# A change to a kernel

A Trainium2 kernel in raw Bass. Each change is traced through the code before it is run; then its result is given, and at the end why.

## The inputs

From the reference program:

~~~python
kernel_name = 'mk_decoder_postln_d1_seqx_r4_ecc4c3'
~~~

The reference program's inputs, by name, type and shape:

~~~text
x: float32 [32, 256, 256]
ctx_1024: float32 [32, 120, 256]
fside_1xSxS2_0: float32 [1, 256, 120]
L0_attn_Wq: float32 [256, 256]
L0_attn_Wk: float32 [16, 256]
L0_attn_Wv: float32 [16, 256]
L0_xattn_W1: float32 [256, 256]
L0_xattn_b1: float32 [256]
L0_xattn_W2: float32 [256, 256]
L0_xattn_b2: float32 [256]
L0_ffn_Wg: float32 [8, 256]
L0_ffn_W1: float32 [8, 1024, 256]
L0_ffn_b1: float32 [8, 1024]
L0_ffn_Wo: float32 [256, 512]
L0_ffn_bo: float32 [256]
~~~

## The kernel

This version passes the check below. Parts that the changes do not touch are left out, as marked.

~~~python
from contextlib import ExitStack
import numpy as np
import concourse.bass as bass
from concourse import mybir
F32 = mybir.dt.float32
BF16 = mybir.dt.bfloat16
F32R = mybir.dt.float32r
U32 = mybir.dt.uint32
ALU = mybir.AluOpType
ACT = mybir.ActivationFunctionType
AX = mybir.AxisListType
P = 128
# ... lines 13 to 17 left out
class Step:
    def __init__(self, j, r):
        self.j, self.r = j, r
    def back(self, k):
        return Step(self.j, self.r - k)
    @property
    def fixed(self):
        return isinstance(self.j, int)
    @property
    def n(self):
        return 4 * self.j + self.r
    @property
    def half(self):
        return 2 * self.j + self.r // 2
    @property
    def s2(self):
        return self.r % 2
# ... lines 35 to 40 stand in the diff
    NH = 16
    DK = D // NH
    DC = D // P
    QC = S // P
    E = io["wg_t"].shape[1]
    UNITS = 16
    SELF_SCALE = DK ** -0.5
    CROSS_SCALE = D ** -0.5
    GROUP = 4 * SC
    NGROUP = B // 4
    STRIDE = dram["stride"]
    def sb(name, shape, dt=F32):
        return ctx.enter_context(nc.sbuf_tensor(name, shape, dt))
    def ps(name, shape, dt=F32):
        return ctx.enter_context(nc.psum_tensor(name, shape, dt))
# ... lines 56 to 62 stand in the diff
    wk = sb("wk", [P, DC, KROWS])
    wv = sb("wv", [P, DC, DK])
    kstack = sb("kstack", [P, 4, S], BF16)
    att = sb("att", [P, 2, QC, D])
    xres = sb("xres", [P, 2, QC, D])
    att_t = sb("att_t", [P, 2, 2 * S])
    vaug = sb("vaug", [P, 4, QC, 32])
# ... lines 70 to 76 stand in the diff
    with (nc.sbuf_tensor("w1", [P, DC, D], F32) as w1, nc.sbuf_tensor("w2t", [P, DC, D], F32) as w2t,
          nc.sbuf_tensor("wc", [P, DC, D], F32) as wc, nc.sbuf_tensor("gram", [P, DC, D], F32) as gram,
          nc.sbuf_tensor("ctx_t", [P, DC, 2, GROUP], F32) as ctx_t):
        pass
    PT = 8
    probs = sb("probs", [P, PT, 2 * S])
    xt = sb("xt", [P, 2, DC, S])
    qpart = sb("qpart", [P, 2, 3, DC, S], BF16)
# ... lines 85 to 125 left out
    x2 = sb("x2", [P, 2, QC, ROW])
# ... lines 127 to 130 left out
    topf = sb("topf", [P, 2, QC, 2])
    gneg = sb("gneg", [P, 2, QC])
    gexp = sb("gexp", [P, 2, QC, E])
# ... lines 134 to 138 left out
    before = sb("before", [P, P], BF16)
    all_ones = sb("all_ones", [P, P], BF16)
    place = sb("place", [P, 2, QC, E])
# ... lines 142 to 144 left out
    PART = 512
    with nc.sbuf_tensor("part_raw", [P, 2, PART], F32) as part_raw:
# ... lines 147 to 168 left out
    sm = {n: sem(n) for n in names}
    def wait(eng, name, value):
        if isinstance(value, int) and value <= 0:
            return
        eng.wait_ge(sm[name], value)
    def done(b, per=1, k=None):
        k = per if k is None else k
        return per * b.n + k
    def active(b):
        return not b.fixed or 0 <= b.n < B
    def clamp(b):
        return Step(0, B - 1) if b.fixed and b.n >= B else b
    def pipeline(eng, step):
        for n in range(B + 7):
            step(Step(0, n))
    def load_context_group(eng, g):
        name = "ctx_group_odd" if g % 2 else "ctx_group_even"
        eng.dma_start(ctx_t[:, :, g % 2, :],
# ... lines 187 to 195 stand in the diff
    def draining(t):
        return t.n > B
    def att_bank(t, g):
        return psS[:, g] if draining(t) else psA
    def context_group(t, u):
        places = [(0, UNITS)] * 2 + [(n, k) for n in (1, 2) for k in (3, 8, 13)]
        return [g for g in range(NGROUP) if t.fixed and (t.n, u) == places[g]]
    def sync(sp):
# ... lines 204 to 219 left out
        def load_experts(t):
# ... lines 221 to 223 left out
            if t.n == B + 1:
                wait(sp, "kv_projected", B)
                wait(sp, "q_stored", 16 * B)
                wait(sp, "q_split", 2 * B)
                wait(sp, "k_split", B)
                load_low(6)
                load_low(7)
            if t.n == B + 3:
                wait(sp, "pv_done", 4 * B)
# ... lines 233 to 236 left out
                wait(sp, "mask_ready", B)
                wait(sp, "y1_ready", B)
                wait(sp, "att_transposed", 2 * B)
                for e in range(E // 2):
                    sp.dma_start(dram["w1_hi"][:, dram["piece"](e)].bitcast(F32), dram["w1_hi_parts"][:, dram["piece"](e)]
                                 ).then_inc(dram["w1_loaded"], 16)
            if t.n == B + 4:
                H2 = dram["b1"].shape[1] // E
                wait(sp, "cross_scored", B)
                sp.dma_start(dram["bo"][:, :], io["bo"].unsqueeze(0).to_broadcast([P, D])
                             ).then_inc(dram["biases_loaded"], 16)
                wait(sp, "score_link", B)
                sp.dma_start(dram["wo_raw"][:, :, :], io["wo_t"].rearrange("(c p) d -> p c d", p=P)
                             ).then_inc(dram["wo_loaded"], 16)
# ... lines 251 to 253 left out
        def load_low(e):
# ... lines 255 to 257 left out
            sp.dma_start(dram["w1_lo"][:, dram["piece"](e)].bitcast(F32), dram["w1_lo_parts"][:, dram["piece"](e)]
                         ).then_inc(dram["w1_loaded"], 16)
# ... lines 260 to 266 left out
        def store_parts(t):
            for k in weight_parts(t.n):
                sp.wait_ge(dram["part_split"], k + 1)
                sp.dma_start(dram["w1_lo_parts"][:, k * PART:(k + 1) * PART], part_lo[:, k % 2].bitcast(F32)
                             ).then_inc(dram[f"lo_stored{k % 2}"], 16)
# ... lines 272 to 277 stand in the diff
                sp.dma_start(xt[:, b.s2], io["x_t"][bass.ds(b.n, 1)].rearrange("o (c p) s -> p (o c) s", p=P)
                             ).then_inc(sm[f"xt_loaded{b.s2}"], 16)
        def step(t):
            load_xt(t)
            load_parts(t)
            if t.fixed and t.n == 0:
                load_setup()
            b = t.back(7)
            if active(b):
                wait(sp, "comb_ready", done(b))
                rows = dram["sum"].rearrange("(b s) d -> b s d", s=S)[bass.ds(b.n, 1)]
                sp.dma_start(rows.rearrange("o (c p) d -> p (o c) d", p=P), x2[:, b.s2, :, 0:D + E]
                             ).then_inc(sm[f"x2_stored{b.s2}"], 16)
            b = t.back(3)
            if active(b):
                wait(sp, "y1_ready", done(b.back(2)))
                sp.dma_start(xres[:, b.s2], io["x"][bass.ds(b.n, 1)].rearrange("o (c p) d -> p (o c) d", p=P)
                             ).then_inc(sm[f"xres_loaded{b.s2}"], 16)
            b = t.back(4)
            if active(b):
                wait(sp, "cross_out", done(b.back(2)))
                sp.dma_start(ctxv[:, b.s2], io["context"][bass.ds(b.n, 1)].rearrange("o k d -> (o k) d")
                             ).then_inc(sm[f"ctxv_loaded{b.s2}"], 16)
            if active(t):
                wait(sp, "q1_cast", done(t))
                wait(sp, "q_split", done(t, 2))
                sp.dma_start(dram["q"][t.s2].rearrange("t (c p) s -> p t c s", p=P), qpart[:, t.s2]
                             ).then_inc(sm["q_stored"], 16)
            b = t.back(2)
            if active(b):
                wait(sp, "m_copied", done(b))
                sp.dma_start(qstack[KROWS:KROWS + MROWS, b.s4], mrows[:, b.s2]).then_inc(sm[f"m_stacked{b.s2}"], 16)
            b = t
            if active(b):
                wait(sp, "q_stored", done(b, 16))
                wait(sp, "scored", done(b.back(4), UNITS))
                for i, part in enumerate(QPART):
                    sp.dma_start(qstack[i * DK:(i + 1) * DK, b.s4],
# ... lines 316 to 321 stand in the diff
    def drained(sp):
        for s in range(2):
            sp.wait_ge(sm[f"x2_stored{s}"], 16 * (B // 2))
            sp.wait_ge(sm[f"dispatched{s}"], 2 * QC * 16 * (B // 2))
    def gpsimd(pool):
        pool.memset(ident[:, :], 0.0).then_inc(sm["pool_chain"], 1)
# ... lines 328 to 330 left out
        pool.memset(all_ones[:, :], 1.0)
        pool.memset(before[:, :], 1.0)
# ... lines 333 to 339 stand in the diff
                  allow_small_or_imprecise_dtypes=True)
        pool.memset(vaug[:, :, :, :], 0.0).then_inc(sm["pool_chain"], 1)
        pool.wait_ge(sm["pool_chain"], 2)
        pool.memset(vaug[:, :, :, DK:DK + 1], 1.0)
        pool.affine_select(out=ident[:, :], in_=ident[:, :], compare_op=ALU.not_equal, fill=1.0, base=0,
                           pattern=[[-1, P]], channel_multiplier=1).then_inc(sm["pool_chain"], 1)
        pool.wait_ge(sm["pool_chain"], 3)
        pool.affine_select(out=before[:, :], in_=before[:, :], compare_op=ALU.is_gt, fill=0.0, base=0,
                           pattern=[[1, P]], channel_multiplier=-1)
# ... lines 349 to 354 stand in the diff
            pool.iota(number[:, :], pattern=[[1, number.shape[1]]], base=0, channel_multiplier=0,
                      allow_small_or_imprecise_dtypes=True)
            pool.memset(upper[:, :, :], 1.0).then_inc(sm["pool_chain"], 1)
# ... lines 358 to 364 stand in the diff
                           ).then_inc(dram["pads_stored"], 16)
            pool.dma_start(dram["lists"][E * STRIDE:E * STRIDE + E * P, :].rearrange("(k p) r -> p k r", p=P),
                           pad[:, E:, :]).then_inc(dram["pads_stored"], 16)
        def rstd(b, var, mv, vare, nmean, out, shift, ready, more=None):
# ... lines 369 to 371 left out
            pool.tensor_tensor(vare[:, b.s2], mv[:, b.s2, :, 1], eps_c[:, :], ALU.add)
            pool.tensor_tensor(nmean[:, b.s2], mv[:, b.s2, :, 0], neg_one[:, :], ALU.mult).then_inc(sm[ready], 1)
# ... lines 374 to 376 left out
            pool.tensor_tensor(shift[:, b.s2], nmean[:, b.s2], out[:, b.s2], ALU.mult).then_inc(sm[ready], 1)
# ... lines 378 to 380 left out
        def dispatch(b, c):
            for k in range(2):
                pool.indirect_dma_start(
                    out=dram["lists"], out_offset=bass.IndirectOffsetOnAxis(
                        ap=slots[:, b.s2, 2 * c + k:2 * c + k + 1], axis=0),
                    in_=x2[:, b.s2, c, :], in_offset=None).then_inc(sm[f"dispatched{b.s2}"], 16)
        def step(t):
            b7, b6, b4 = t.back(7), t.back(6), t.back(4)
            if active(b6) and draining(t):
                power(b6, vare2, rstd2, "rstd2_ready")
            elif active(b6):
                rstd(b6, "var2_ready", mv2, vare2, nmean2, rstd2, shift2, "rstd2_ready")
            if active(t):
                wait(pool, "q_rest", done(t))
                wait(pool, "q_stored", done(t.back(2), 16))
                pool.tensor_tensor(qpart[:, t.s2, 1], qrest[:, t.s2], one_c[:, :].unsqueeze(2).to_broadcast([P, DC, S]),
                                   ALU.mult).then_inc(sm["q_split"], 1)
                wait(pool, "slots_ready", done(b7))
                wait(pool, "q_split", 2 * t.n + 1)
                pool.tensor_tensor(qpart[:, t.s2, 2], qrest[:, t.s2], qpart[:, t.s2, 1], ALU.subtract
                                   ).then_inc(sm["q_split"], 1)
            if t.n == 0:
                expert_constants()
            if active(b7):
                if not active(t):
                    wait(pool, "slots_ready", done(b7))
                dispatch(b7, 0)
            if active(b4):
                wait(pool, "att_normed", done(b4, 2))
                wait(pool, f"xres_loaded{b4.s2}", 16 * b4.half + 16)
                pool.tensor_tensor(y1[:, b4.s2], att[:, b4.s2], xres[:, b4.s2], ALU.add).then_inc(sm["y1_ready"], 1)
            if active(b7):
                dispatch(b7, 1)
            if active(b4):
                if draining(t):
                    power(b4, vare1, rstd1, "rstd1_ready")
                    wait(pool, "score_link", done(b4.back(2)))
                else:
                    rstd(b4, "var1_ready", mv1, vare1, nmean1, rstd1, shift1, "rstd1_ready",
                         ("score_link", done(b4.back(2))))
                if t.fixed and t.n == 4:
                    wait(pool, "setup_loaded", 16 * 6)
                    wait(pool, "bias_copied", NGROUP)
                pool.tensor_tensor(mask_b[:, b4.s2], mask[:, :, :],
                                   keybias[:, bass.ds(b4.n * SC, SC)].unsqueeze(1).to_broadcast([P, QC, SC]), ALU.add
                                   ).then_inc(sm["mask_ready"], 1)
        pipeline(pool, step)
    def tensor(pe):
# ... lines 429 to 485 left out
        def att_transpose(t, g):
            b = t.back(4)
            wait(pe, "att_copied", 2 * b.n + g + 1)
            if draining(t):
                wait(pe, "max_reduced", UNITS * B)
# ... lines 491 to 510 left out
        def step(t):
# ... lines 512 to 627 left out
            if t.n == B + 5:
                keep_busy(80)
        pipeline(pe, step)
    def scalar(act):
        copy = nc.scalar.copy
        act.wait_ge(sm["consts_made"], 1)
        def round_part(k):
# ... lines 635 to 640 stand in the diff
        def copy_projections():
            act.wait_ge(sm["wc_product"], 1)
            for oc in range(DC):
# ... lines 644 to 667 left out
        def step(t):
            b2, b3, b4, b5, b6 = (t.back(k) for k in range(2, 7))
            for u in range(UNITS):
# ... lines 671 to 708 left out
                if u == 10 and active(b5):
                    wait(act, "cprob_transposed", done(b5))
                    wait(act, "cross_out", done(b5.back(2)))
                    copy(cprob_t[:, b5.s2], psB[0:SC, 0:S]).then_inc(sm["cprobt_copied"], 1)
                if u == 11 and active(b6):
                    wait(act, "gate_max", done(b6))
                    wait(act, "comb_ready", done(b6.back(2)))
# ... lines 716 to 721 left out
                if u == 12 and active(t):
# ... lines 723 to 726 left out
                    copy(kstack[0:KROWS, t.s4], psB[0:KROWS, 0:S]).then_inc(sm["kv_cast"], 1)
# ... lines 728 to 747 left out
    def vector(dve):
# ... lines 749 to 751 left out
        def copy_vectors():
            dve.wait_ge(sm["setup_loaded"], 16 * 6)
            dve.wait_ge(sm["c_product"], 1)
            v.tensor_tensor(cvec[:, :], psT[:, 0, 0:DC], b2c[:, :], ALU.add).then_inc(sm["wc_copied"], 1)
# ... lines 756 to 790 left out
        def split_max(b, k):
# ... lines 792 to 798 left out
            if k == 1:
                v.tensor_tensor(r, m, part[:, 0], ALU.subtract).then_inc(sm["m_link"], 1)
            elif k == 2:
                v.tensor_copy(part[:, 1], r).then_inc(sm["m_link"], 1)
            else:
                v.tensor_tensor(part[:, 2], r, part[:, 1], ALU.subtract).then_inc(sm["m_split"], 1)
        def own_rstd(b, mv, vare, out, shift, var, ready, k):
            if k == 0:
                wait(dve, var, done(b))
                v.tensor_scalar(vare[:, b.s2], mv[:, b.s2, :, 1], EPS, None, ALU.add).then_inc(sm[ready], 1)
# ... lines 809 to 858 left out
        def step(t):
            b1, b2, b4, b5, b6, b7 = (t.back(k) for k in (1, 2, 4, 5, 6, 7))
            gate = lambda k: dve.wait_ge(sm["gate_link"], done(b6, 7, k))
            for u in range(UNITS):
# ... lines 863 to 886 left out
                if u == 1 and active(b7):
                    wait(dve, "slot_link", 3 * b7.n + 2)
                    v.tensor_reduce(slotf[:, b7.s2], chosen[:, b7.s2], AX.X, ALU.add).then_inc(sm["slot_link"], 1)
# ... lines 890 to 903 left out
                if u == 4 and active(b5):
# ... lines 905 to 907 left out
                    v.scalar_tensor_tensor(cscore[:, b5.s2], psA[:, 0:QC * SC].rearrange("p (c k) -> p c k", c=QC),
                                           CROSS_SCALE, mask_b[:, b5.s2], ALU.mult, ALU.add).then_inc(sm["score_link"], 1)
# ... lines 910 to 934 left out
                if u == 10 and active(b6):
                    gate(2)
                    v.tensor_copy(topf[:, b6.s2], topi[:, b6.s2, :, 0:2]).then_inc(sm["gate_link"], 1)
# ... lines 938 to 957 left out
                if u == 12 and active(b6):
                    wait(dve, "gate_exp", done(b6))
                    v.scalar_tensor_tensor(gden[:, b6.s2], gsum[:, b6.s2], GATE_EPS, gtop[:, b6.s2, :, 0], ALU.mult,
                                           ALU.add).then_inc(sm["gate_link"], 1)
# ... lines 962 to 984 left out
                if u == 10:
                    for k in weight_parts(t.n):
                        dve.wait_ge(dram["part_rounded"], k + 1)
                        v.tensor_tensor(part_lo[:, k % 2], part_raw[:, k % 2], high_half(k).bitcast(F32), ALU.subtract
                                        ).then_inc(dram["part_split"], 1)
            if t.fixed and t.n == 0:
                copy_vectors()
            for g in context_group(t, UNITS):
                copy_keybias(g)
            if active(b6):
# ... lines 995 to 1005 stand in the diff
                now, then = base[:, b6.s2, :], base[:, 1 - b6.s2, :]
                v.tensor_tensor(place[:, b6.s2], count[:, 0:QC, :], now.unsqueeze(1).to_broadcast([P, QC, E]), ALU.add)
                v.tensor_tensor(then, count[:, QC, :], now, ALU.add).then_inc(sm["slot_link"], 1)
        pipeline(dve, step)
    return {"sync": sync, "drained": drained, "gpsimd": gpsimd, "tensor": tensor, "scalar": scalar, "vector": vector}
def experts(nc, ctx, io, dram):
    base, ident, neg_half, neg_one, eps_c = (dram[k] for k in ("base", "ident", "neg_half", "neg_one", "eps_c"))
    number, listbase, upper = dram["number"], dram["listbase"], dram["upper"]
    T = dram["sum"].shape[0]
    D = io["x"].shape[2]
    E, _, H2 = io["f1_t"].shape
# ... lines 1017 to 1023 stand in the diff
    PAIRS = T // (QC * P)
    def sb(name, shape, dt=F32):
        return ctx.enter_context(nc.sbuf_tensor(name, shape, dt))
# ... lines 1027 to 1039 stand in the diff
    below = sb("below", [P, E, E])
    upto = sb("upto", [P, E])
# ... lines 1042 to 1060 stand in the diff
    mv = sb("mv3", [P, 4, QC, 2])
    vare = sb("vare3", [P, 4, QC])
    rstd = sb("rstd3", [P, 4, QC])
    nmean = sb("nmean3", [P, 4, QC])
    shift = sb("shift3", [P, 4, QC])
    psX = ps("psX", [P, 2, 512])
    psHa = ps("psHa", [P, 2, 512])
# ... lines 1068 to 1081 stand in the diff
    def wait(eng, name, value):
        if isinstance(value, int) and value <= 0:
            return
        eng.wait_ge(sm[name], value)
# ... lines 1086 to 1102 stand in the diff
        with eng.Fori(2, PAIRS // 4) as j:
            for r in range(4):
# ... lines 1105 to 1111 stand in the diff
        eng.wait_ge(dram["pads_stored"], 32)
        eng.wait_ge(sm["pads_placed"], 1)
        for e in lists:
            row = eng.value_load(pad_tab[0:1, e:e + 1], min_val=0, max_val=(E - 1) * STRIDE + T)
            eng.dma_start(dram["lists"][bass.ds(row, P), :], dram["pad_rows"][e * P:(e + 1) * P, :]
                          ).then_inc(sm["pads_written"], 16)
    def sync(sp, drained):
        copy_pads(sp, range(0, E // 2))
        drained(sp)
        sp.wait_ge(sm["tables_ready"], 2)
# ... lines 1122 to 1130 stand in the diff
            wait(sp, "y_ready", done(t.back(4), QC))
# ... lines 1132 to 1138 stand in the diff
            load_x2(Step(0, n))
        for s in range(4):
            sp.wait_ge(sm[f"g_stored{s}"], 16 * ((TILES - s + 3) // 4))
        def pair_step(t):
            if active(t, PAIRS):
                load_rows(t)
                if not t.fixed or t.n >= 4:
                    load_x2(t)
        pair_pipeline(sp, pair_step)
# ... lines 1148 to 1172 stand in the diff
                wait(pool, "normed", done(b.back(4)))
                pool.tensor_tensor(vare[:, b.s4], mv[:, b.s4, :, 1], eps_c[:, :], ALU.add)
                pool.tensor_tensor(nmean[:, b.s4], mv[:, b.s4, :, 0], neg_one[:, :], ALU.mult
# ... lines 1176 to 1179 left out
                pool.tensor_tensor(shift[:, b.s4], nmean[:, b.s4], rstd[:, b.s4], ALU.mult
                                   ).then_inc(sm["rstd3_ready"], 1)
        pair_pipeline(pool, pair_step)
    def tensor(pe):
        mm = nc.tensor.matmul
        pe.wait_ge(sm["tables_ready"], 2)
        pe.wait_ge(dram["w1_loaded"], 16 * (E + E // 2))
# ... lines 1187 to 1195 left out
        def expert(w, e, first):
            return lambda k: w[:, bass.ds(e * (DC * H2) + (k * H2 + first), H)]
        def load_expert(i):
            return pe.value_load(exp_tab[0:1, bass.ds(i.n, 1)], min_val=0, max_val=E - 1)
        ahead = []
        def step(t):
            i = t.back(1)
# ... lines 1203 to 1212 stand in the diff
                wait(pe, "xet_rounded", done(i))
                wait(pe, "hb_ready", done(i.back(2)))
                product(psHb[:, i.s2, :], xet_hi[:, i.s2], xet_lo[:, i.s2], expert(w1_hi, e, H), expert(w1_lo, e, H), DC,
                        lambda: wait(pe, "xet_split", done(i))).then_inc(sm["b_product"], 1)
# ... lines 1217 to 1223 stand in the diff
            if isinstance(m, int) and m == 0:
                pe.wait_ge(dram["wo_split"], 1)
            wait(pe, "gt_rounded", m + 1)
            wait(pe, "y_ready", m - 1)
            product(psY[:, c, 0:D], gt_hi[:, c], gt_lo[:, c], lambda k: wo_hi[:, k], lambda k: wo_lo[:, k], HC,
                    lambda: wait(pe, "gt_split", m + 1)).then_inc(sm["y_product"], 1)
        def pair_step(t):
# ... lines 1231 to 1241 stand in the diff
                if c == 1 and active(t, PAIRS):
                    combine(QC * t.n, t, 0)
        pair_pipeline(pe, pair_step)
    def scalar(act):
        copy = nc.scalar.copy
        copy_pads(act, range(E // 2, E))
        act.wait_ge(dram["wo_loaded"], 16)
        copy(wo_hi[:, :, :], wo_raw[:, :, :]).then_inc(dram["wo_rounded"], 1)
        def step(t):
            if active(t):
                wait(act, "x_transposed", done(t))
                wait(act, "a_product", done(t.back(2)))
                copy(xet_hi[:, t.s2], psX[:, t.s2, 0:D]).then_inc(sm["xet_rounded"], 1)
            i = t.back(1)
            if active(i):
                wait(act, "hb_ready", done(i))
                wait(act, "g_ready", done(i.back(2)))
                nc.scalar.activation(sig[:, i.s2], hb[:, i.s2], ACT.Sigmoid).then_inc(sm["sig_ready"], 1)
        pipeline(act, step)
        def pair_step(t):
            for c in range(QC):
                if active(t, PAIRS):
                    wait(act, "g_transposed", QC * t.n + c + 1)
                    wait(act, "y_product", QC * t.n + c - 1)
                    copy(gt_hi[:, c], psG[:, c]).then_inc(sm["gt_rounded"], 1)
            b = t.back(3)
            if active(b, PAIRS):
                wait(act, "rstd3_ready", 3 * b.n + 3)
                wait(act, f"result_stored{b.s4}", ring(b))
# ... lines 1271 to 1278 left out
        for s in range(4):
            act.wait_ge(sm[f"result_stored{s}"], 16 * (PAIRS // 4))
    def vector(dve):
        v = nc.vector
        links = 0
        def link(ins):
            nonlocal links
            links += 1
            ins.then_inc(sm["table_link"], 1)
            dve.wait_ge(sm["table_link"], links)
        last = base[:, 0, :]
        v.tensor_copy(pad_tab[:, :], last).then_inc(sm["pads_placed"], 1)
# ... lines 1291 to 1295 left out
        v.tensor_scalar(skip[:, :], ntile[:, :], -float(P), float(STRIDE), ALU.mult, ALU.add)
        link(v.tensor_reduce(upto[:, :], below[:, :, :], AX.X, ALU.add))
        link(v.tensor_tensor(past[:, :, :], number[:, :].unsqueeze(2).to_broadcast([P, TILES, E]),
                             upto[:, :].unsqueeze(1).to_broadcast([P, TILES, E]), ALU.is_ge))
        link(v.tensor_tensor(past_skip[:, :, :], past[:, :, :], skip[:, :].unsqueeze(1).to_broadcast([P, TILES, E]),
                             ALU.mult))
        link(v.tensor_reduce(rowf[:, :], past_skip[:, :, :], AX.X, ALU.add))
        link(v.scalar_tensor_tensor(rowf[:, :], number[:, :], float(P), rowf[:, :], ALU.mult, ALU.add))
# ... lines 1304 to 1309 stand in the diff
        dve.wait_ge(sm["tables_ready"], 2)
        dve.wait_ge(dram["wo_split"], 1)
        dve.wait_ge(dram["biases_loaded"], 16 * (1 + E))
        def step(t):
            x, i = t, t.back(1)
            if active(x):
                wait(dve, "xet_rounded", done(x))
                v.tensor_tensor(xet_lo[:, x.s2], psX[:, x.s2, 0:D], xet_hi[:, x.s2].bitcast(F32), ALU.subtract
                                ).then_inc(sm["xet_split"], 1)
            if active(i):
                e = dve.value_load(exp_tab[0:1, bass.ds(i.n, 1)], min_val=0, max_val=E - 1)
                wait(dve, "b_product", done(i))
# ... lines 1322 to 1337 stand in the diff
            wait(dve, "gt_rounded", QC * t.n + c + 1)
            v.tensor_tensor(gt_lo[:, c], psG[:, c], gt_hi[:, c].bitcast(F32), ALU.subtract
                            ).then_inc(sm["gt_split"], 1)
        def finish(b, c):
            wait(dve, "y_product", QC * b.n + c + 1)
            if c == 0:
                wait(dve, "normed", done(b.back(4)))
                wait(dve, "x2_biased", done(b))
            v.tensor_tensor(y[:, b.s4, c, :], psY[:, c, 0:D], x2in[:, b.s4, c, 0:D], ALU.add).then_inc(sm["y_ready"], 1)
        def pair_step(t):
            b, q = t.back(1), t.back(2)
            if active(t, PAIRS):
                wait(dve, f"x2_loaded{t.s4}", ring(t) + 16)
                v.tensor_reduce(csum[:, t.s2], x2in[:, t.s4, :, D:D + E], AX.X, ALU.add).then_inc(sm["csum_ready"], 1)
# ... lines 1352 to 1356 left out
            if active(t, PAIRS):
                wait(dve, "csum_ready", done(t))
# ... lines 1359 to 1361 left out
                last.then_inc(sm["x2_biased"], 1)
# ... lines 1363 to 1366 left out
            if active(b, PAIRS):
                wait(dve, "y_ready", QC * b.n + QC)
# ... lines 1369 to 1376 left out
def decoder_layer(nc, io, out):
    B, S, D = io["x"].shape
    E = io["wg_t"].shape[1]
    H2 = io["f1_b"].shape[1]
    T = B * S
    stride = T + P
    with ExitStack() as ctx:
# ... lines 1384 to 1392 stand in the diff
            "out": out,
            "semaphores": ctx,
            "w1_piece": D // P * H2,
            "piece": lambda e: slice(e * (D // P) * H2, (e + 1) * (D // P) * H2),
        }
        DC, H, QC, W1 = D // P, H2 // 2, 2, E * (D // P) * H2
        for name, shape in (("base", [P, 2, E]), ("ident", [P, P]), ("neg_half", [P, QC]), ("neg_one", [P, QC]),
                            ("eps_c", [P, QC]), ("number", [P, 2 * T // P + E - 1]), ("listbase", [P, E]), ("upper", [P, E, E])):
# ... lines 1401 to 1407 stand in the diff
                dram[name] = late.enter_context(nc.sbuf_tensor(name, shape, dt))
            place("b1", [P, E * H2])
            place("bo", [P, D])
# ... lines 1411 to 1419 stand in the diff
            first = attention(nc, early, io, dram)
        block = ctx.enter_context(nc.Block())
        @block.sync
        def _(sp):
            first["sync"](sp)
            second["sync"](sp, first["drained"])
# ... lines 1426 to 1441 left out
def kernel(**inputs):
# ... lines 1443 to 1445 left out
    D = a["x"].shape[2]
# ... lines 1447 to 1467 left out
    for name, array in laid.items():
        array = np.ascontiguousarray(array)
        arrays[f"in_{name}"] = array
        io[name] = nc.dram_tensor(f"in_{name}", array.shape, mybir.dt.from_np(array.dtype), kind="ExternalInput").ap()
    out = nc.dram_tensor("out", a["x"].shape, F32, kind="ExternalOutput").ap()
    decoder_layer(nc, io, out)
    result = run_bass_kernel_spmd(nc, [arrays], core_ids=[0])
    return result.results[0]["out"]
~~~

## The check

Each version is built for the chip and then run in the instruction-level simulator with its race detector on. The run must end, and the outputs must be finite and agree with the reference within bounds. A version can fail by a data race, a semaphore race, a deadlock, NaN or inf, wrong values, a read of memory that it has not written, or a refusal by the build. The simulator fills memory that was never written with NaN and refuses most reads of bytes that still belong to an earlier tile.

## Change 1, to the kernel above

~~~diff
--- before.py
+++ after.py
@@ -35,6 +35,15 @@
     @property
     def s4(self):
         return self.r % 4
+class Tile(Step):
+    @property
+    def n(self):
+        return 8 * self.j + self.r
+    @property
+    def s8(self):
+        return self.r % 8
+    def back(self, k):
+        return Tile(self.j, self.r - k)
 def attention(nc, ctx, io, dram):
     B, S, D = io["x"].shape
     SC = io["context"].shape[1]
@@ -56,7 +65,7 @@
     def sem(name):
         return dram["semaphores"].enter_context(nc.semaphore(name))
     base, ident, neg_half, neg_one, eps_c = (dram[k] for k in ("base", "ident", "neg_half", "neg_one", "eps_c"))
-    ROW = D + E + 2
+    ROW = D + E + 1
     keymap = sb("keymap", [P, DC, B * SC])
     keybias = sb("keybias", [P, B * SC])
     wq = sb("wq", [P, DC, D])
@@ -70,7 +79,8 @@
     ksmall = sb("ksmall", [P, 2, S], BF16)
     uvec_all = sb("uvec_all", [P, DC, P])
     rden = sb("rden", [P, 2, QC * 8])
-    with nc.sbuf_tensor("pad", [P, 2 * E, ROW], F32) as pad:
+    ZROWS = 4
+    with nc.sbuf_tensor("pad", [P, 2 * E, ROW], F32) as pad, nc.sbuf_tensor("zeros", [P, dram["g_rows"].shape[1]], F32) as zeros:
         pass
     sb("w1_hi_high", [P, dram["w1_piece"] * E // 2])
     qstack = sb("qstack", [P, 4, NH, S], BF16)
@@ -187,9 +197,10 @@
                       io["context_t"][:, g * GROUP:(g + 1) * GROUP].rearrange("(c p) k -> p c k", p=P)
                       ).then_inc(sm[name], 16)
     def weight_parts(n):
-        if n in (1, 17):
-            return range(n - 1, n + 1)
-        return range(n, n + 1) if 2 <= n < 16 or 18 <= n < 32 else range(0)
+        if n in (3, 4, 5, 19, 20, 21):
+            first = 2 * (n % 16 - 3) + n // 16 * 16
+            return range(first, first + 2)
+        return range(n, n + 1) if 6 <= n < 16 or 22 <= n < 32 else range(0)
     def high_half(k):
         first = dram["w1_piece"] * E // 2 + k % 16 * PART
         return dram["w1_hi"][:, first:first + PART]
@@ -272,6 +283,15 @@
                 if k < 16:
                     sp.dma_start(dram["w1_hi_parts"][:, k * PART:(k + 1) * PART], high_half(k).bitcast(F32)
                                  ).then_inc(dram[f"hi_stored{k % 2}"], 16)
+        def clear_rows(t):
+            places = dram["g_rows"].rearrange("(p k) h -> p k h", p=P)
+            pieces = places.shape[1] // ZROWS
+            if t.n == 0:
+                sp.wait_ge(dram["zeros_made"], 1)
+            for n in range(t.n * pieces // 3, (t.n + 1) * pieces // 3) if t.n < 3 else ():
+                sp.dma_start(places[:, n * ZROWS:(n + 1) * ZROWS, :],
+                             zeros[:, :].unsqueeze(1).to_broadcast([P, ZROWS, zeros.shape[1]])
+                             ).then_inc(dram["rows_cleared"], 16)
         def load_xt(b):
             if active(b):
                 wait(sp, "kv_projected", done(b.back(2)))
@@ -316,6 +336,7 @@
                                  dram["q"][b.s2, part].rearrange("(h d) s -> d h s", d=DK)
                                  ).then_inc(sm[f"q_stacked{b.s2}"], 16)
             store_parts(t)
+            clear_rows(t)
             if t.fixed:
                 load_experts(t)
         pipeline(sp, step)
@@ -333,7 +354,7 @@
         pool.iota(base[:, 0, :], pattern=[[STRIDE, E]], base=0, channel_multiplier=0,
                   allow_small_or_imprecise_dtypes=True)
         for s in range(2):
-            pool.iota(x2[:, s, :, D + E], pattern=[[2 * P, QC]], base=2 * s * S, channel_multiplier=2,
+            pool.iota(x2[:, s, :, D + E], pattern=[[P, QC]], base=s * S, channel_multiplier=1,
                       allow_small_or_imprecise_dtypes=True)
         pool.memset(one_c[:, :], 1.0)
         pool.iota(iota_e[:, :, :], pattern=[[0, QC], [1, E]], base=0, channel_multiplier=0,
@@ -349,6 +370,7 @@
         pool.tensor_copy(ident_b[:, :], ident[:, :]).then_inc(sm["consts_made"], 1)
         def expert_constants():
             number, listbase, upper = dram["number"], dram["listbase"], dram["upper"]
+            pool.memset(zeros[:, :], 0.0).then_inc(dram["zeros_made"], 1)
             pool.memset(pad[:, :, :], 0.0).then_inc(sm["pool_chain"], 1)
             pool.iota(listbase[:, :], pattern=[[STRIDE, E]], base=0, channel_multiplier=0,
                       allow_small_or_imprecise_dtypes=True)
@@ -358,7 +380,7 @@
             pool.wait_ge(sm["pool_chain"], 5)
             pool.affine_select(out=upper[:, :, :], in_=upper[:, :, :], compare_op=ALU.is_ge, fill=0.0, base=0,
                                pattern=[[1, E], [-1, E]], channel_multiplier=0)
-            pool.iota(pad[:, :, D + E], pattern=[[2 * P, 2 * E]], base=2 * B * S, channel_multiplier=2,
+            pool.iota(pad[:, :, D + E], pattern=[[P, 2 * E]], base=B * S, channel_multiplier=1,
                       allow_small_or_imprecise_dtypes=True).then_inc(sm["pool_chain"], 1)
             pool.wait_ge(sm["pool_chain"], 6)
             pool.dma_start(dram["pad_rows"].rearrange("(k p) r -> p k r", p=P), pad[:, 0:E, :]
@@ -635,6 +657,7 @@
             act.wait_ge(dram[f"part_loaded{k % 2}"], 16 * (k // 2 + 1))
             if k == 0:
                 act.wait_ge(dram["pads_stored"], 32)
+                act.wait_ge(dram["rows_cleared"], 16 * (dram["g_rows"].shape[0] // (P * ZROWS)))
             if k >= 16:
                 act.wait_ge(dram[f"hi_stored{k % 2}"], 16 * ((k - 16) // 2 + 1))
             copy(high_half(k), part_raw[:, k % 2]).then_inc(dram["part_rounded"], 1)
@@ -995,11 +1018,11 @@
                 gate(7)
                 wait(dve, "hot_ready", done(b6))
                 for c in range(QC):
-                    v.scalar_tensor_tensor(x2[:, b6.s2, c, D:D + E], gexp[:, b6.s2, c, :],
+                    last = v.scalar_tensor_tensor(x2[:, b6.s2, c, D:D + E], gexp[:, b6.s2, c, :],
                                                   gden[:, b6.s2, c:c + 1], hotsum[:, b6.s2, c, :], ALU.mult, ALU.mult)
-                v.tensor_copy(x2[:, b6.s2, :, D + E + 1], topf[:, b6.s2, :, 0]).then_inc(sm["comb_ready"], 1)
+                last.then_inc(sm["comb_ready"], 1)
                 if not b6.fixed or b6.n >= 2:
-                    v.tensor_scalar(x2[:, b6.s2, :, D + E], x2[:, b6.s2, :, D + E], float(4 * S), None, ALU.add)
+                    v.tensor_scalar(x2[:, b6.s2, :, D + E], x2[:, b6.s2, :, D + E], float(2 * S), None, ALU.add)
                 wait(dve, "counted", done(b6))
                 wait(dve, "slot_link", 3 * b6.n - 2)
                 count = psB[:, 0:3 * E].rearrange("p (c e) -> p c e", e=E)
@@ -1017,7 +1040,7 @@
     H = H2 // 2
     DC, HC = D // P, H // P
     ROW = dram["lists"].shape[1]
-    ID, FIRST = D + E, D + E + 1
+    ID = D + E
     STRIDE = dram["stride"]
     TILES = 2 * T // P + E - 1
     QC = 2
@@ -1027,13 +1050,13 @@
     def ps(name, shape, dt=F32):
         return ctx.enter_context(nc.psum_tensor(name, shape, dt))
     I32 = mybir.dt.int32
-    rows, row_sum, x2in, y, result = (dram[k] for k in ("rows", "row_sum", "x2in", "y", "result"))
+    rows, x2in, y, result = (dram[k] for k in ("rows", "x2in", "y", "result"))
     w1_hi, w1_lo, b1, bo = dram["w1_hi"], dram["w1_lo"], dram["b1"], dram["bo"]
     wo_hi = sb("wo_hi", [P, HC, D], F32R)
     wo_lo = sb("wo_lo", [P, HC, D], F32R)
     with nc.sbuf_tensor("wo_raw", [P, HC, D], F32) as wo_raw:
         dram["wo_raw"] = wo_raw
-    g = sb("g", [P, 4, H])
+    hb = sb("hb", [P, 2, H])
     cnt = sb("cnt", [P, E])
     cnti = sb("cnti", [P, E], I32)
     ntile = sb("ntile", [P, E])
@@ -1042,19 +1065,23 @@
     skip = sb("skip", [P, E])
     with (nc.sbuf_tensor("gt_hi", [P, 2, HC * P], F32R) as gt_hi, nc.sbuf_tensor("gt_lo", [P, 2, HC * P], F32R) as gt_lo):
         pass
+    with nc.sbuf_tensor("g", [P, 4, H], F32) as g:
+        pass
     past = sb("past", [P, TILES, E])
     past_skip = sb("past_skip", [P, TILES, E])
     rowf = sb("rowf", [P, TILES])
     expf = sb("expf", [P, TILES])
     row_tab = sb("row_tab", [P, TILES], I32)
     exp_tab = sb("exp_tab", [P, TILES], I32)
+    turn = sb("turn", [P, TILES])
+    turn_tab = sb("turn_tab", [P, TILES], I32)
     pad_tab = sb("pad_tab", [P, E], I32)
-    xe = sb("xe", [P, 4, ROW])
-    hb = sb("hb", [P, 2, H])
+    xe = sb("xe", [P, 8, ROW])
     sig = sb("sig", [P, 2, H])
     xet_hi = sb("xet_hi", [P, 2, DC * P], F32R)
     xet_lo = sb("xet_lo", [P, 2, DC * P], F32R)
-    away = sb("away", [P, 4])
+    place = sb("place2", [P, 4])
+    zero = sb("zero", [P, 1])
     slot = sb("slot", [P, 4], U32)
     csum = sb("csum2", [P, 2, QC])
     stats = sb("stats3", [P, 4, QC, 6])
@@ -1068,14 +1095,15 @@
     psHb = ps("psHb", [P, 2, 512])
     psG = psHa
     psY = psHb
-    names = ["pads_written", "table_link", "tables_ready", "pads_placed",
+    names = ["pads_written", "table_link", "tables_ready", "turns_ready", "zero_ready", "pads_placed",
              "xe_loaded0", "xe_loaded1", "xe_loaded2", "xe_loaded3",
+             "xe_loaded4", "xe_loaded5", "xe_loaded6", "xe_loaded7",
              "x_transposed", "b_product", "a_product",
-             "xet_rounded", "xet_split", "sig_ready", "away_ready",
+             "xet_rounded", "xet_split", "sig_ready", "place_ready",
              "hb_ready", "ha_ready", "g_ready", "g_stored0", "g_stored1", "g_stored2", "g_stored3",
              "rows_loaded0", "rows_loaded1", "rows_loaded2", "rows_loaded3",
              "x2_loaded0", "x2_loaded1", "x2_loaded2", "x2_loaded3",
-             "rows_added", "g_transposed", "gt_rounded", "gt_split", "y_product", "csum_ready", "x2_biased", "y_ready",
+             "g_transposed", "gt_rounded", "gt_split", "y_product", "csum_ready", "x2_biased", "y_ready",
              "stats3_ready", "var3_ready", "rstd3_ready", "normed",
              "result_stored0", "result_stored1", "result_stored2", "result_stored3"]
     sm = {n: dram["semaphores"].enter_context(nc.semaphore(n)) for n in names}
@@ -1086,17 +1114,19 @@
     def done(i, per=1):
         return per * (i.n + 1)
     def ring(i):
-        return 16 * (i.j + i.r // 4)
+        return 16 * ((2 if isinstance(i, Tile) else 1) * i.j + i.r // 4)
+    def ring8(i):
+        return 16 * (i.j + i.r // 8)
     def active(i, count=TILES):
         return not i.fixed or 0 <= i.n < count
     def pipeline(eng, step):
-        for r in range(8):
-            step(Step(0, r))
-        with eng.Fori(2, TILES // 4) as j:
-            for r in range(4):
-                step(Step(j, r))
-        for r in range(TILES % 4 + 3):
-            step(Step(TILES // 4, r))
+        for r in range(16):
+            step(Tile(0, r))
+        with eng.Fori(2, TILES // 8) as j:
+            for r in range(8):
+                step(Tile(j, r))
+        for r in range(TILES % 8 + 3):
+            step(Tile(TILES // 8, r))
     def pair_pipeline(eng, step):
         for r in range(8):
             step(Step(0, r))
@@ -1105,7 +1135,7 @@
                 step(Step(j, r))
         for r in range(4):
             step(Step(PAIRS // 4, r))
-    stored_rows = dram["g_rows"][0:2 * T, :].rearrange("(b p c k) h -> b p c (k h)", p=P, c=QC, k=2)
+    stored_rows = dram["g_rows"][0:T, :].rearrange("(b p c) h -> b p c h", p=P, c=QC)
     x2_rows = dram["sum"].rearrange("(b p c) d -> b p c d", p=P, c=QC)
     out = dram["out"].rearrange("b s d -> (b s) d").rearrange("(b p c) d -> b p c d", p=P, c=QC)
     def copy_pads(eng, lists):
@@ -1122,9 +1152,9 @@
         sp.wait_ge(sm["pads_written"], 16 * E)
         def step(t):
             if active(t):
-                wait(sp, "g_ready", done(t.back(4)))
+                wait(sp, "g_ready", done(t.back(8)))
                 row = sp.value_load(row_tab[0:1, bass.ds(t.n, 1)], min_val=0, max_val=E * STRIDE + (E - 1) * P)
-                sp.dma_start(xe[:, t.s4], dram["lists"][bass.ds(row, P), :]).then_inc(sm[f"xe_loaded{t.s4}"], 16)
+                sp.dma_start(xe[:, t.s8], dram["lists"][bass.ds(row, P), :]).then_inc(sm[f"xe_loaded{t.s8}"], 16)
         pipeline(sp, step)
         sp.wait_ge(sm["a_product"], TILES)
         def load_x2(t):
@@ -1132,7 +1162,7 @@
             sp.dma_start(x2in[:, t.s4], x2_rows[bass.ds(t.n, 1)].rearrange("o p c d -> (o p) c d")
                          ).then_inc(sm[f"x2_loaded{t.s4}"], 16)
         def load_rows(t):
-            wait(sp, "rows_added", done(t.back(4), QC))
+            wait(sp, "g_transposed", done(t.back(4), QC))
             sp.dma_start(rows[:, t.s4], stored_rows[bass.ds(t.n, 1)].rearrange("o p c h -> (o p) c h")
                          ).then_inc(sm[f"rows_loaded{t.s4}"], 16)
         for n in range(4):
@@ -1148,25 +1178,32 @@
     def gpsimd(pool):
         def step(t):
             o = t.back(2)
+            turn = None
+            for m in range(1, 4):
+                before = o.back(m)
+                if active(o) and (not o.fixed or o.n >= 8):
+                    turn = pool.value_load(turn_tab[0:1, bass.ds(o.n, 1)], min_val=0, max_val=16) if turn is None else turn
+                    wait(pool, f"g_stored{before.s4}", ring(before) + turn)
+                elif active(o) and before.n >= 0:
+                    wait(pool, f"g_stored{before.s4}", ring(before) + 16)
+            if active(o):
+                wait(pool, "g_ready", done(o))
             if active(t):
-                wait(pool, f"xe_loaded{t.s4}", ring(t) + 16)
-                wait(pool, "g_ready", done(o))
-                pool.tensor_tensor(away[:, t.s4:t.s4 + 1], xe[:, t.s4, FIRST:FIRST + 1],
-                                   expf[:, bass.ds(t.n, 1)], ALU.subtract).then_inc(sm["away_ready"], 1)
+                wait(pool, f"xe_loaded{t.s8}", ring8(t) + 16)
+                pool.tensor_tensor(place[:, t.s4:t.s4 + 1], xe[:, t.s8, ID:ID + 1], zero[:, :], ALU.add
+                                   ).then_inc(sm["place_ready"], 1)
+            elif active(o):
+                pool.tensor_tensor(place[:, o.s4:o.s4 + 1], xe[:, o.s8, ID:ID + 1], zero[:, :], ALU.add)
             if active(o):
-                if not active(t):
-                    wait(pool, "g_ready", done(o))
                 pool.indirect_dma_start(out=dram["g_rows"], out_offset=bass.IndirectOffsetOnAxis(
-                    ap=slot[:, o.s4:o.s4 + 1], axis=0), in_=g[:, o.s4], in_offset=None
+                    ap=slot[:, o.s4:o.s4 + 1], axis=0), in_=g[:, o.s4], in_offset=None, compute_op=ALU.add
                     ).then_inc(sm[f"g_stored{o.s4}"], 16)
+        pool.wait_ge(dram["rows_cleared"], 16 * (dram["g_rows"].shape[0] // (P * 4)))
+        pool.wait_ge(sm["turns_ready"], 1)
+        pool.memset(zero[:, :], 0.0).then_inc(sm["zero_ready"], 1)
+        pool.wait_ge(sm["zero_ready"], 1)
         pipeline(pool, step)
         def pair_step(t):
-            if active(t, PAIRS):
-                wait(pool, f"rows_loaded{t.s4}", ring(t) + 16)
-                for c in range(QC):
-                    wait(pool, "g_transposed", QC * t.n + c - 3)
-                    pool.tensor_tensor(row_sum[:, t.s2 * QC + c], rows[:, t.s4, c, 0:H], rows[:, t.s4, c, H:2 * H], ALU.add
-                                       ).then_inc(sm["rows_added"], 1)
             b = t.back(3)
             if active(b, PAIRS):
                 wait(pool, "var3_ready", done(b))
@@ -1203,10 +1240,10 @@
             if active(i):
                 e = ahead.pop() if ahead else load_expert(i)
             if active(t):
-                wait(pe, f"xe_loaded{t.s4}", ring(t) + 16)
+                wait(pe, f"xe_loaded{t.s8}", ring8(t) + 16)
                 wait(pe, "xet_split", done(t.back(2)))
                 for k in range(DC):
-                    last = nc.tensor.transpose(psX[:, t.s2, k * P:(k + 1) * P], xe[:, t.s4, k * P:(k + 1) * P],
+                    last = nc.tensor.transpose(psX[:, t.s2, k * P:(k + 1) * P], xe[:, t.s8, k * P:(k + 1) * P],
                                                ident[:, :])
                 last.then_inc(sm["x_transposed"], 1)
             if active(i):
@@ -1217,7 +1254,7 @@
                 wait(pe, "ha_ready", done(i.back(2)))
                 product(psHa[:, i.s2, :], xet_hi[:, i.s2], xet_lo[:, i.s2], expert(w1_hi, e, 0), expert(w1_lo, e, 0), DC,
                         lambda: None).then_inc(sm["a_product"], 1)
-            if active(i) and active(t) and t.r % 4 != 3:
+            if active(i) and active(t) and t.r % 8 != 7:
                 ahead.append(load_expert(t))
         pipeline(pe, step)
         def combine(m, s, c):
@@ -1231,11 +1268,12 @@
             b = t.back(1)
             for c in range(QC):
                 if active(t, PAIRS):
-                    wait(pe, "rows_added", QC * t.n + c + 1)
+                    if c == 0:
+                        wait(pe, f"rows_loaded{t.s4}", ring(t) + 16)
                     wait(pe, "gt_split", QC * t.n + c - 1)
                     for k in range(HC):
                         last = nc.tensor.transpose(psG[:, c, k * P:(k + 1) * P],
-                                                   row_sum[:, t.s2 * QC + c, k * P:(k + 1) * P], ident[:, :])
+                                                   rows[:, t.s4, c, k * P:(k + 1) * P], ident[:, :])
                     last.then_inc(sm["g_transposed"], 1)
                 if c == 0 and active(b, PAIRS):
                     combine(QC * t.n - 1, b, 1)
@@ -1304,6 +1342,8 @@
         v.tensor_scalar(row_tab[:, :], rowf[:, :], float(E * STRIDE + (E - 1) * P), None, ALU.min).then_inc(sm["tables_ready"], 1)
         link(v.tensor_reduce(expf[:, :], past[:, :, :], AX.X, ALU.add))
         v.tensor_scalar(exp_tab[:, :], expf[:, :], float(E - 1), None, ALU.min).then_inc(sm["tables_ready"], 1)
+        link(v.tensor_tensor(turn[:, 1:TILES], expf[:, 1:TILES], expf[:, 0:TILES - 1], ALU.not_equal))
+        v.tensor_scalar(turn_tab[:, 1:TILES], turn[:, 1:TILES], 16.0, None, ALU.mult).then_inc(sm["turns_ready"], 1)
         dve.wait_ge(dram["wo_rounded"], 1)
         v.tensor_tensor(wo_lo[:, :, :], wo_raw[:, :, :], wo_hi[:, :, :].bitcast(F32), ALU.subtract
                         ).then_inc(dram["wo_split"], 1)
@@ -1322,16 +1362,15 @@
                 wait(dve, "sig_ready", done(i.back(2)))
                 v.tensor_tensor(hb[:, i.s2], psHb[:, i.s2, :], b1[:, bass.ds(e * H2 + H, H)], ALU.add
                                 ).then_inc(sm["hb_ready"], 1)
-                wait(dve, "away_ready", done(i))
+                wait(dve, "place_ready", done(i))
                 wait(dve, f"g_stored{i.s4}", ring(i))
-                v.scalar_tensor_tensor(slot[:, i.s4:i.s4 + 1], away[:, i.s4:i.s4 + 1], 0.0, xe[:, i.s4, ID:ID + 1],
-                                       ALU.not_equal, ALU.add)
+                v.tensor_copy(slot[:, i.s4:i.s4 + 1], place[:, i.s4:i.s4 + 1])
                 wait(dve, "a_product", done(i))
                 v.tensor_tensor(g[:, i.s4], psHa[:, i.s2, :], b1[:, bass.ds(e * H2, H)], ALU.add
                                 ).then_inc(sm["ha_ready"], 1)
                 wait(dve, "ha_ready", done(i))
                 wait(dve, "sig_ready", done(i))
-                v.scalar_tensor_tensor(g[:, i.s4], g[:, i.s4], xe[:, i.s4, bass.ds(e + D, 1)], sig[:, i.s2], ALU.mult,
+                v.scalar_tensor_tensor(g[:, i.s4], g[:, i.s4], xe[:, i.s8, bass.ds(e + D, 1)], sig[:, i.s2], ALU.mult,
                                        ALU.mult).then_inc(sm["g_ready"], 1)
         pipeline(dve, step)
         def split_rows(t, c):
@@ -1384,9 +1423,9 @@
         dram = {
             "q": nc.dram_tensor("q_parts", (2, 3, D, S), BF16, kind="Internal").ap(),
             "sum": nc.dram_tensor("sums", (T, D + E), F32, kind="Internal").ap(),
-            "g_rows": nc.dram_tensor("g_rows", (2 * (T + 2 * E * P), H2 // 2), F32, kind="Internal").ap(),
-            "lists": nc.dram_tensor("lists", (E * (stride + P), D + E + 2), F32, kind="Internal").ap(),
-            "pad_rows": nc.dram_tensor("pad_rows", (E * P, D + E + 2), F32, kind="Internal").ap(),
+            "g_rows": nc.dram_tensor("g_rows", (T + 2 * E * P, H2 // 2), F32, kind="Internal").ap(),
+            "lists": nc.dram_tensor("lists", (E * (stride + P), D + E + 1), F32, kind="Internal").ap(),
+            "pad_rows": nc.dram_tensor("pad_rows", (E * P, D + E + 1), F32, kind="Internal").ap(),
             "w1_lo_parts": nc.dram_tensor("w1_lo_parts", (P, E * (D // P) * H2), F32, kind="Internal").ap(),
             "w1_hi_parts": nc.dram_tensor("w1_hi_parts", (P, E // 2 * (D // P) * H2), F32, kind="Internal").ap(),
             "stride": stride,
@@ -1401,7 +1440,7 @@
             dram[name] = ctx.enter_context(nc.sbuf_tensor(name, shape, F32))
         for name in ("biases_loaded", "part_loaded0", "part_loaded1", "part_rounded", "part_split", "lo_stored0",
                      "lo_stored1", "hi_stored0", "hi_stored1",
-                     "w1_loaded", "wo_loaded", "wo_rounded", "wo_split", "pads_stored"):
+                     "w1_loaded", "wo_loaded", "wo_rounded", "wo_split", "pads_stored", "zeros_made", "rows_cleared"):
             dram[name] = ctx.enter_context(nc.semaphore(name))
         with ExitStack() as late:
             def place(name, shape, dt=F32):
@@ -1411,9 +1450,9 @@
             with nc.sbuf_tensor("result", [P, 4, QC, D], F32) as result:
                 dram["result"] = result
             place("w1_hi", [P, W1], F32R)
-            with (nc.sbuf_tensor("rows", [P, 4, QC, 2 * H], F32) as rows, nc.sbuf_tensor("row_sum", [P, 4, H], F32) as row_sum,
+            with (nc.sbuf_tensor("rows", [P, 4, QC, H], F32) as rows,
                   nc.sbuf_tensor("x2in", [P, 4, QC, D + E], F32) as x2in, nc.sbuf_tensor("y", [P, 4, QC, D], F32) as y):
-                dram.update(rows=rows, row_sum=row_sum, x2in=x2in, y=y)
+                dram.update(rows=rows, x2in=x2in, y=y)
             place("w1_lo", [P, W1], F32R)
             second = experts(nc, late, io, dram)
         with ExitStack() as early:
~~~

### Trace

1. The hunks, in order.
 - `Tile` counts eight per loop trip; `ROW` drops from D+E+2 to D+E+1.
 - `zeros` is allocated beside `pad`, under `w1_hi_high`.
 - `weight_parts` moves to steps 3–15 and 19–31.
 - `clear_rows` zeroes `g_rows` on the sync queue; semaphores `zeros_made` and `rows_cleared` are new. ACT waits on the latter at k==0.
 - The ids become single tokens; the FIRST column goes; `comb_ready` moves to the last `scalar_tensor_tensor`.
 - In `experts`: `hb` moves under `wo_raw`, `g` under `past`; `turn`, `turn_tab`, `place2` and `zero` are new; `xe` has 8 slots.
 - The scatter becomes an accumulate; `row_sum` and `rows_added` go; `rows` halves; `g_rows` halves.

2. Sizes. `psHa` is [P,2,512] and holds one H, so H=512 and H2=1024. Sixteen parts of 512 are half of W1, so E·DC=16. `vaug` needs DK<32, which fits D=256, DC=2, E=8. The part range and `drained` fit B=32; QC=2 gives S=256, T=8192, TILES=135, PAIRS=32.

3. Does `g` overwrite live tables? `g` is 4·512·4 = 8192 bytes and is released at once, so the tensors after it start at its address. `past` is 135·8·4 = 4320 and `past_skip` another 4320, together 8640. So `rowf`, `expf`, `row_tab`, `exp_tab` and `turn_tab` lie past byte 8192. `past` is last read by the linked reduce into `expf`, on the vector queue ahead of every `g` write. The overlay holds. `gt_hi`/`gt_lo` share those bytes too, but are first written after `rows_loaded`, which follows the sync waits on all `g_stored`.

4. `hb` over `wo_raw`: HC·D·4 = 4·256·4 = 4096, and `hb` is 2·512·4 = 4096, an exact cover. `hb` is written after `dve.wait_ge(dram["wo_split"], 1)`, which follows both readers of `wo_raw`. `cnt` lies beyond.

5. `pad` is 16·265·4 = 16960, plus `zeros` 2048 = 19008, inside the 32768 of `w1_hi_high`. The first overwriter is `round_part(0)`, which waits for `pads_stored` 32 and `rows_cleared`.

6. Counting the clears: `g_rows` has 10240 rows, k=80, pieces=20. Steps 0, 1, 2 issue 6, 7 and 7 = 20 DMAs, value 320. ACT and Pool wait for 16·(10240/512)=320. Equal, and every row is covered.

7. Can clearing deadlock? Sync at step 0 already waits for `q_split` 2, which Pool gives just before `expert_constants`, whose `zeros` memset comes first on the printed lines. ACT meets the wait at step 3, and sync issues the last clears at the end of step 2. That step waits for `m_copied` of batch 0, whose producer is left out. Nothing printed makes it later than ACT's `round_part(0)`.

8. Weight parts: n=3 gives 0,1; 4 gives 2,3; 5 gives 4,5; 6–15 give k=n; 19 gives 16,17; 21 gives 20,21; 22–31 give k=n. All 32, in order, once. Two parts in one step already occurred at n=1. `load_parts` is left out; `store_parts` of step 3 precedes step 4 on the sync queue.

9. `Tile` arithmetic. Prologue n=0..15, loop j=2..15 gives 16..127, tail 128..137. At j=2, r=0, o=Tile(2,-2): n=14, s4=2, s8=6, `ring`=16·(4−1)=48, and 14//4=3 agrees. `ring8`=16·(2−1)=16, and 14//8=1 agrees. `ahead` is skipped at r%8==7, so no register crosses a loop edge; tile 134 is loaded at r=6 and popped at r=7.

10. `xe` reuse: sync waits `g_ready` of t−8. That covers the vector read, the PE transposes (through the product) and Pool's `place` read (through `place_ready`). `place[t.s4]` is rewritten after `g_ready` of t−2, so the read for t−4 is over. The extra tail write for o=133,134 follows `g_ready(o)`, after that tile's slot copy.

11. Are accumulates to one row ordered? Accumulating DMAs lose updates when two are in flight on the same bytes, the Trainium skill warns, and in this kernel the completion semaphores order them. Tokens repeat only across experts. For o<8 Pool waits for the three previous tiles fully. For o≥8 a changed `expf` makes `turn`=16, so `ring(before)+16` waits for o−1, o−2 and o−3; o−4 is covered by `wait(dve, f"g_stored{i.s4}", ring(i))` before the slot write, then `g_ready(o)`. A tile with `turn`=0 shares its expert with o−1, and the expert's first tile already made Pool wait. Within a DMA ids are unique: each list has its own pads T+128e+p, and the tail tiles take rows of the last E blocks, at most seven of them. No two unordered DMAs meet a row.

12. Semaphore counts: one DMA per `g_stored` slot is in flight, since the next slot write waits for the last. Waits stand on multiples of 16. `turn_tab[0]` is unwritten but Pool reads from 8 on; `turns_ready` orders the rest.

13. Does Pool's wait for `g_stored` of t−3 cycle with the vector queue? Vector handles i=t−1 and needs `place_ready(t−1)`, given one Pool step earlier; Pool needs `g_ready(t−2)`. No cycle. An accumulating indirect DMA issues from GpSimd, as the Trainium skill demands for accumulation.

14. Pair phase: the removed adds took waits on `rows_loaded`, `g_transposed` and `rows_added` with them. PE now waits `rows_loaded` at c==0; sync reloads after `g_transposed` 2(t−3), which covers both reads of slot t−4. PSUM `psG` reuse waits `gt_split` 2n+c−1. Tail reads of `psHa` lie before `g_ready`, `g_stored`, `rows_loaded`. `stored_rows` uses token 256b+2p+c, the same view as `x2_rows` and `out`.

15. `comb_ready`: sync stores columns 0:D+E only, so the later id add touches other bytes. Ids start at s·256+128c+p and grow by 512 per reuse, the token number.

16. Moved addresses: tables now sit about 4 KiB lower, and `zero` is written by Pool after `turns_ready`, without `drained`. Could they land on `x2` or `slots` while the last dispatch runs? Early sizes are left out, so this cannot be settled. The late space shrinks by nearly 3 KiB, so space is no issue.

17. Weighing: no printed line yields a fault. The riskiest access is the accumulate across experts, closed by `wait(pool, f"g_stored{before.s4}", ring(before) + turn)` with the vector slot wait. Left over are the unseen overlay addresses, where a data race would be the likely form. The forecast is a pass.

Verdict before the run: it passes the check (chance of passing: 73 in 100).

### Result

The version passed the check. It also gave the right result on a Trainium2 chip.

## Why change 1 passed

A near version failed with a data race:

~~~text
RaceCondition: Single-core race (core 0)
WRITE(cnt) without proper synchronization with prior op WRITE(wo_raw) that updates wo_loaded to 16, but this WRITE only waited on wo_loaded >= 0. The prior op is SDMA packets on HWDGE queue of SP (qSPDynamicHW) engines 0,1,2,3,4,5,6,7,8,9,10,11,12,13,14,15 (#511 on engine 0).
Prior Instruction I-920 :  SP DMACopy wait:S[score_link]>=32 out=[dt.float32@wo_raw_set:[[1024, 128], [256, 4], [1, 256]]] in=[dt.float32@in_wo_t_set:[[256, 128], [32768, 4], [1, 256]]] queue=qSPDynamicHW mode=Copy oob_is_err=True cce_op=AluOpType.bypass single_packet=False ant_dge_precooked=True  update:S[wo_loaded]+=16
[cut]
~~~

From that version to this one:

~~~diff
--- before.py
+++ after.py
@@ -1057,4 +1057,5 @@
     with nc.sbuf_tensor("wo_raw", [P, HC, D], F32) as wo_raw:
         dram["wo_raw"] = wo_raw
+    hb = sb("hb", [P, 2, H])
     cnt = sb("cnt", [P, E])
     cnti = sb("cnti", [P, E], I32)
@@ -1077,5 +1078,4 @@
     pad_tab = sb("pad_tab", [P, E], I32)
     xe = sb("xe", [P, 8, ROW])
-    hb = sb("hb", [P, 2, H])
     sig = sb("sig", [P, 2, H])
     xet_hi = sb("xet_hi", [P, 2, DC * P], F32R)
~~~

The easiest place to break was the memory behind `wo_raw`. `with nc.sbuf_tensor("wo_raw", [P, HC, D], F32) as wo_raw:` frees its bytes at once, so the next tensor shares its address. The message gives HC=4 and D=256: 4096 bytes per partition.

In the kernel before the change, `g` stood there (4·512·4 = 8192 bytes) and kept `cnt` beyond them. The change moves `g` under `past`. The line `hb = sb("hb", [P, 2, H])`, 2·512·4 = 4096 bytes, covers the gap exactly. `hb` is first written after `dve.wait_ge(dram["wo_split"], 1)`, which follows both readers of `wo_raw`.

The near version left `hb` behind `xe`, so `cnt` took the address of `wo_raw`. The message names the pair: `WRITE(cnt)` against the load I-920, the write having "only waited on wo_loaded >= 0". The write of `cnt` is in left-out lines. It belongs to the table building, which needs no `wo_raw` and so likely runs ahead of `dve.wait_ge(dram["wo_rounded"], 1)`.

The rule, from the code and the message: a tensor laid over a load's target must be first written behind a wait for that load, unless the load itself waits for that tensor's last use. On the chip the near version was not run; this version gave the right result.

The trace in hindsight. The forecast was right. Step 4 decided it: "an exact cover", the `wo_split` wait, and "`cnt` lies beyond", though it does not say that `cnt` is written early. The message confirms HC=4, D=256 and, by `score_link>=32`, B=32.



Step 7 rests on the left-out producer of `m_copied` and on left-out ACT lines, step 8 on `load_parts`, step 16 on early addresses. The simulator pass settles, for that build, the doubts over the deadlock in step 7 and the overlay in step 16. Step 17 ranked the accumulate as riskiest; the near failure lay in the layout instead.

To carry over. When a change moves a tensor that stood over a released buffer, find which tensor now takes that address, and check that its first write waits for the load into the buffer and for the buffer's last readers, unless the load itself waits for that tensor's last use.
